# A change to a kernel

A Trainium2 kernel in raw Bass. Each change is traced through the code before it is run; then its result is given, and at the end why.

## The inputs

From the reference program:

~~~python
kernel_name = 'mk_seq_postln_d1_jaxref_r4_9fa705'
~~~

The reference program's inputs, by name, type and shape:

~~~text
L0_attn_x: float32 [8, 1024, 256]
L0_attn_w_qkv: float32 [768, 256]
L0_attn_b_qkv: float32 [768]
L0_attn_w_lepe: float32 [256, 1, 3]
L0_attn_b_lepe: float32 [256]
L0_ffn_k0: bool [512, 1024]
L0_ffn_k1: bool [1024, 1024]
L0_ffn_k2: bool [1024, 256]
L0_ffn_s0: float32 []
L0_ffn_s1: float32 []
L0_ffn_s2: float32 []
~~~

## The kernel

This version passes the check below. Parts that the changes do not touch are left out, as marked.

~~~python
from contextlib import ExitStack
import numpy as np
import concourse.bass as bass
from concourse import mybir
ALU = mybir.AluOpType
ACT = mybir.ActivationFunctionType
AXIS_XY = mybir.AxisListType.XY
AXIS_X = mybir.AxisListType.X
F32 = mybir.dt.float32
I32 = mybir.dt.int32
F16 = mybir.dt.float16
U8 = mybir.dt.uint8
P = 128
NB, N, C = 8, 1024, 256
H, D = 16, 16
F = 1024
T = N // P
KC = C // P
KF = F // P
PAIRS = H // 2
RING = 4
LEAD = 4
PARTS = 2
ROWS = P // 2
STACK = 3 * D
LIMIT_SCALE = 2.0 ** 12
MAX_ONES = 2.0 ** 15
# ... lines 28 to 32 left out
SPLIT_OPS = 12
START_OPS = (8, 10, 12, 14)
SUM_OPS = 2
# ... lines 36 to 42 stand in the diff
NORMALISE_STEPS = (2 * T + 7, 6 * T + 1)
LOAD = 16 * 8
PROJ = ("qA", "qB", "kA", "kB")
def b_units(kind):
    if kind == "first":
        return [("V", 0), ("V", 1)]
    if kind == "start":
        return [*(("proj", ct) for ct in range(4)), ("scale", 0), ("V", 0), ("scale", 1), ("V", 1)]
    proj = kind not in ("last", "end")
    l0 = lambda th: [("L0", th, u) for u in range(4)]
    l1 = lambda th: [("L1", th, u) for u in range(4)]
    order = [("hT", 0), ("hT", 1), ("proj", 0), ("proj", 1), *l0(0), ("scale", 0), *l1(0),
             ("proj", 2), ("proj", 3), *l0(1), ("scale", 1), ("L2", 0), *l1(1), ("V", 0), ("V", 1), ("L2", 1)]
    return [u for u in order if proj or u[0] not in ("proj", "scale", "V")]
EARLY_PAIR = 1
EARLY_UNITS = [*(("proj", ct) for ct in range(4)), ("scale", 0), ("scale", 1)]
def has_scores(kind, j, kt):
    return kind != "last" or (j + 1) * T + kt + LEAD < PAIRS * T
def has_max_rows(kind, j):
    return kind != "last" or j < PAIRS - 1
def o_rows_pair(kind, j, kt):
    if kt == 2 and j != PAIRS // 2 and not (j == 0 and kind == "first"):
        return j - 1
    return None
def plan_units(kind):
    def attention(units):
# ... lines 69 to 75 stand in the diff
    def stage_b(extra=(), which=None):
        n = 0
        for i, u in enumerate(which or b_units(kind)):
            yield u, ((0, 1), (2, 3), (4, 5))[n % 3]
            n += 1
            if i == 1:
                yield from ((x, (6,)) for x in extra)
    if kind == "start":
        scores = [("S", -1, v, h) for v in range(T + LEAD) for h in range(2)]
        scores.insert(2 * (T + 1), ("max rows", -1))
        return [*stage_b(), *attention(scores)]
    if kind == "end":
        return [(("O rows", -1), (6,)), *stage_b()]
    units = []
    for first in (0, PAIRS // 2):
# ... lines 91 to 109 left out
READERS = {"S": ("dve", "dve"), "T": ("act", "act"), "proj": ("act", "act"), "hT": ("act", "dve"),
           "L0": ("act", "dve"), "L1": ("act", "dve"), "L2": ("dve", "dve"), "V": ("dve", "dve"),
           "O rows": ("dve", "dve"), "max rows": ("dve", "dve"), "scale": ("dve", "dve")}
class Units:
    BANKS = 7
    def __init__(self, psum, full, free):
        self.psum, self.full, self.free = psum, full, free
        self.bank, self.nth, self.before, self.total = {}, {}, {}, {}
        left = {}
        for kind, previous in (("start", None), ("first", "start"), ("mid", "first"), ("last", "mid"),
# ... lines 120 to 122 left out
            waited = {"act": -NB * N, "dve": -NB * N}
            for u, banks in plan_units(kind):
                first, last = READERS[u[0]]
# ... lines 126 to 150 left out
    def half(self, kind, unit, i):
        return self.psum[:, self.bank[kind, unit][i], :]
# ... lines 153 to 159 left out
    def wait_free(self, eng, kind, b, unit, source=None):
# ... lines 161 to 164 left out
        for e, n in need.items():
            wait(eng, self.free[e], self.count(kind, b, ("free", e), n))
    def wait_full(self, eng, kind, b, unit):
        e = READERS[unit[0]][0]
        wait(eng, self.full[e], self.count(kind, b, ("full", e), self.nth[kind, unit][0]))
    def wait_read(self, eng, kind, b, unit):
        e = READERS[unit[0]][1]
        wait(eng, self.free[e], self.count(kind, b, ("free", e), self.nth[kind, unit][1]))
    def wait_previous_read(self, eng, kind, b, e):
        wait(eng, self.free[e], self.count(kind, b, ("free", e), 0))
def wait(eng, sem, value):
    if isinstance(value, int) and value <= 0:
        return
    eng.wait_ge(sem, value)
def wait_apart(eng, sem, value, long_over):
    if not isinstance(value, int):
        value = eng.to_reg(value)
    eng.wait_ge(*long_over)
    eng.wait_ge(sem, value)
# ... lines 184 to 188 left out
def build(nc, x, xT, wT, b_qk, b_v, w_lepe, b_lepe, cos, sin, k0, k1, k2, s0, s1, s2, out):
    with ExitStack() as ctx:
        def sb(name, shape, dt):
            return ctx.enter_context(nc.sbuf_tensor(name, shape, dt))
        def sem(name):
            return ctx.enter_context(nc.semaphore(name))
# ... lines 195 to 204 left out
        probs = sb("probs", [P, 4, N], F32)
        wT_sb = sb("wT_sb", [P, KC, 3 * C], F32)
        w0 = sb("w0", [P, KC, F], F16)
        w1 = sb("w1", [P, KF, F], F16)
        w2 = sb("w2", [P, KF, C], F16)
# ... lines 210 to 212 left out
        parts = sb("parts", [P, PARTS, N], F16)
        hT = sb("hT", [P, 2, KC, N], F16)
        h0T = sb("h0T", [P, 2, KF, N // 2], F16)
        h1T = sb("h1T", [P, 2, KF, N // 2], F16)
# ... lines 217 to 223 stand in the diff
        part_sum = sb("part_sum", [P, 2], F32)
        masked_sum = sb("masked_sum", [P, 2, H], F32)
        bound = sb("bound", [P, 2, H], F32)
        bound_pow2 = sb("bound_pow2", [P, 2, H], F32)
        bound_own = sb("bound_own", [P, 2, H], F32)
        bound_row = sb("bound_row", [P, 2], F32)
        in_scale = sb("in_scale", [P, 2], F32)
# ... lines 231 to 238 stand in the diff
        var_eps = sb("var_eps", [P, T], F32)
        neg_mean = sb("neg_mean", [P, T], F32)
# ... lines 241 to 250 left out
        parts_b = hT[:].rearrange("p a k n -> p (a k n)")[:, 0:PARTS * N]\
# ... lines 252 to 258 left out
        o_bank = ctx.enter_context(nc.psum_tensor("o_bank", [P, 512], F32))
# ... lines 260 to 271 left out
        stack_loaded = [sem(f"stack_loaded{i}") for i in range(RING)]
        max_loaded = sem("max_loaded")
# ... lines 274 to 276 left out
        pool_setup = sem("pool_setup")
        dve_setup = sem("dve_setup")
        weights_ready = sem("weights_ready")
        max_split = sem("max_split")
        head_summed = sem("head_summed")
        scale_made = sem("scale_made")
        exp_scale_taken = sem("exp_scale_taken")
        pv_done = sem("pv_done")
        o_copied = sem("o_copied")
        v_copied = sem("v_copied")
# ... lines 287 to 292 left out
        ln_stats = sem("ln_stats")
# ... lines 294 to 296 left out
        units = Units(unit_banks, unit_full, unit_free)
# ... lines 298 to 308 left out
        def _(sp):
            def load_stacks(b, j):
                r = j % RING
                for h in range(2):
                    cols = slice((2 * j + h) * N, (2 * j + h + 1) * N)
                    hi, lo_end, row = slice(0, D), 2 * D, h * ROWS
                    sp.dma_start(q_stack[row:row + lo_end, r], q_rows[b, 0:lo_end, cols]).then_inc(stack_loaded[r], 16)
                    sp.dma_start(q_stack[row + lo_end:row + STACK, r], q_rows[b, hi, cols]).then_inc(stack_loaded[r], 16)
                    sp.dma_start(k_stack[row:row + D, r], k_rows[b, hi, cols]).then_inc(stack_loaded[r], 16)
                    sp.dma_start(k_stack[row + D:row + STACK, r], k_rows[b, 0:lo_end, cols])\
                      .then_inc(stack_loaded[r], 16)
            def load_max(kind, b, j):
# ... lines 321 to 329 stand in the diff
                sp.dma_start(v_ext[0:P - 1, T + 1, :], v_ext[1:P, 1, :]).then_inc(edges_loaded, 16)
            def store_out(m):
# ... lines 332 to 356 left out
            sp.wait_ge(pool_setup, 6)
# ... lines 358 to 387 left out
            sp.wait_ge(out_stored, 16 * (NB + 1))
        @block.tensor
        def _(pe):
            def score_half(unit, j, t, h, half):
                r, row = j % RING, h * ROWS
# ... lines 393 to 396 left out
            def score_T_half(kind, b, j, kt, h, half):
                r, row, end = j % RING, h * ROWS, h * ROWS + STACK + PARTS
# ... lines 399 to 403 left out
            def score_pair(kind, b, j, kt, h, ahead):
                unit = ("S", j, kt, h)
                for half in range(2):
                    if ahead is not None:
                        if half == 0:
                            units.wait_free(pe, kind, b, unit)
                        last = score_half((kind, unit), ahead // T, ahead % T, h, half)
                        if half == 1:
                            last.then_inc(units.full_sem(unit), 1)
                    score_T_half(kind, b, j, kt, 1 - h, half)
            def start_scores(v):
                pair = [("S", -1, v, h) for h in range(2)]
                for h in range(2):
                    units.wait_free(pe, "start", 0, pair[h])
                for half in range(2):
                    for h in range(2):
                        last = score_half(("start", pair[h]), v // T, v % T, h, half)
                        if half == 1:
                            last.then_inc(units.full_sem(pair[h]), 1)
# ... lines 423 to 454 stand in the diff
                pe.wait_ge(o_copied, b * PAIRS + (j + 1))
                units.wait_free(pe, kind, b, unit)
                for blk in range(4):
                    last = nc.tensor.transpose(units.half(kind, unit, 0)[:, blk * P:(blk + 1) * P],
                                               o_sb[:, blk * P:(blk + 1) * P], ident[:])
                last.then_inc(units.full_sem(unit), 1)
            def project(kind, b, ct):
                unit = ("proj", ct)
                units.wait_free(pe, kind, b, unit)
                for half in range(2):
                    for kc in range(KC):
                        last = nc.tensor.matmul(units.half(kind, unit, half),
# ... lines 467 to 469 left out
                last.then_inc(units.full_sem(unit), 1)
            def project_v(kind, b, half):
                unit = ("V", half)
                units.wait_free(pe, kind, b, unit)
                for t in range(4):
                    for kc in range(KC):
                        col = (4 * half + t) * P
                        last = nc.tensor.matmul(units.half(kind, unit, t // 2)[:, t % 2 * C:(t % 2 + 1) * C], xT_sb[:, kc, col:col + P],
                                                wT_sb[:, kc, 2 * C:3 * C], start=kc == 0, stop=kc == KC - 1)
                last.then_inc(units.full_sem(unit), 1)
            def transpose_h(kind, b, kc):
                unit = ("hT", kc)
                units.wait_free(pe, kind, b, unit)
                for t in range(T):
                    last = nc.tensor.transpose(units.half(kind, unit, t // 4)[:, t % 4 * P:(t % 4 + 1) * P], hres[:, t, kc * P:(kc + 1) * P], ident[:])
                last.then_inc(units.full_sem(unit), 1)
            def hidden(kind, b, layer, th, u):
                unit = (layer, th, u)
                tiles = KC if layer == "L0" else KF
                for k in range(tiles):
# ... lines 490 to 494 left out
                    for i in range(2):
                        m = (2 * u + i) * P
                        for part in range(2):
# ... lines 498 to 501 left out
                            last = nc.tensor.matmul(units.half(kind, unit, i), w, a,
                                                    start=k == 0 and part == 0,
                                                    stop=k == tiles - 1 and part == 1)
                last.then_inc(units.full_sem(unit), 1)
            def ffn_out(kind, b, th):
                unit = ("L2", th)
                units.wait_free(pe, kind, b, unit, ("L1", th, 3))
                for t in range(4):
                    for k in range(KF):
                        for part in range(2):
                            last = nc.tensor.matmul(units.half(kind, unit, t // 2)[:, t % 2 * C:(t % 2 + 1) * C],
# ... lines 513 to 515 left out
                last.then_inc(units.full_sem(unit), 1)
            def stage_b(kind, b, after_unit, which=None):
                for n, unit in enumerate(which or b_units(kind)):
                    if unit == ("hT", 0):
                        pe.wait_ge(ln_done, b * (2 * T) - T)
                    if unit == ("proj", 0):
                        pe.wait_ge(xT_loaded, b * 16 + 32 if kind != "start" else 16)
                    if unit == ("proj", 2) and kind == "start":
                        pe.wait_ge(w_kv_loaded, 16)
                    if unit[0] == "proj":
                        project(kind, b, unit[1])
                    elif unit[0] == "V":
                        project_v(kind, b, unit[1])
                    elif unit[0] == "scale":
                        head_bounds(kind, b, unit[1])
                    elif unit[0] == "hT":
                        transpose_h(kind, b, unit[1])
                    elif unit[0] == "L2":
                        ffn_out(kind, b, unit[1])
                    else:
                        hidden(kind, b, *unit)
                    if n in after_unit:
                        after_unit[n]()
            def stack_uses(b, j):
                return (b * (PAIRS // RING) + (j // RING + 1)) * LOAD
            pe.wait_ge(w_q_loaded, 16)
            stage_b("start", 0, {})
            for v in range(T + LEAD):
                j = v // T
# ... lines 545 to 551 stand in the diff
                for j in range(PAIRS):
# ... lines 553 to 559 stand in the diff
                        if kt == 0:
                            pe.wait_ge(max_loaded, b * (PAIRS * MAX_LOAD) + (j + 1) * MAX_LOAD)
                        if ahead % T == 0 and has_scores(kind, j, kt):
                            n = ahead // T
# ... lines 564 to 579 stand in the diff
        def _(act):
# ... lines 581 to 593 stand in the diff
                nc.scalar.activation(o_sb[:], o_bank[:], ACT.Copy).then_inc(o_copied, 1)
            def wait_o_rows(kind, b, j):
# ... lines 596 to 602 stand in the diff
            def next_v(kind, b, j):
                n = j + RING
                if n < PAIRS:
                    copy_v(b, n)
                elif kind != "last":
                    if j == RING:
                        units.wait_read(act, kind, b, ("V", 1))
                    copy_v(b + 1, n - PAIRS)
            def elu_inputs(kind, b, ct):
# ... lines 612 to 615 left out
                if ct % 2 == 0 and kind == "first":
                    act.wait_ge(start_split, START_OPS[-1])
                elif ct % 2 == 0 and kind == "mid":
                    act.wait_ge(split_done, b * (2 * SPLIT_OPS) + ct // 2 * SPLIT_OPS)
                exp_out, relu_out = (work_of(kind, ct // 2)[:, 2 * (ct % 2) + i].rearrange("p (a n) -> p a n", a=2)
                                     for i in range(2))
                nc.scalar.activation(exp_out, units.both(kind, unit), ACT.Exp, bias=bias_qk[:, ct:ct + 1])
# ... lines 623 to 633 stand in the diff
                if unit[0] == "hT":
                    ins = nc.scalar.activation(hT[:, 0, unit[1], :].rearrange("p (a n) -> p a n", a=2), s,
                                               ACT.Copy, scale=H_SCALE)
# ... lines 637 to 641 left out
            def stage_b(kind, b, after_unit, which=None):
                for n, unit in enumerate(which or b_units(kind)):
                    if unit[0] == "proj":
                        elu_inputs(kind, b, unit[1])
                    elif unit[0] in ("hT", "L0", "L1"):
                        high_part(kind, b, unit)
                    if n in after_unit:
                        after_unit[n]()
            def normalise(m2, which, t):
                if t == 0:
                    act.wait_ge(ln_scale, (m2 + which + 1) * 3)
# ... lines 653 to 655 left out
            stage_b("start", 0, {})
            act.wait_ge(pool_setup, 4)
            units.wait_read(act, "start", 0, ("V", 1))
# ... lines 659 to 674 stand in the diff
                            next_v(kind, b, j - 1)
                        for which, start in enumerate(NORMALISE_STEPS):
                            if kind != "first" and 0 <= j * T + kt - start < T:
                                normalise(b * 2 - 2, which, j * T + kt - start)
            over_batches(act, iteration)
            copy_o("end", NB, -1)
            for t in range(T // 2):
                normalise(2 * NB - 2, 0, t)
            stage_b("end", NB, {})
            for t in range(T // 2):
                normalise(2 * NB - 2, 1, t)
        @block.vector
        def _(dve):
            def row_max(kind, b, unit, parity, t, h):
# ... lines 689 to 708 stand in the diff
                units.wait_full(dve, kind, b, unit)
                o = units.half(kind, unit, 0).rearrange("p (g c) -> p g c", c=32)
                nc.vector.reciprocal(rden[:], o[:, :, D]).then_inc(reciprocal_done, 1)
                dve.wait_ge(reciprocal_done, b * PAIRS + (j + 1))
                if pair == 0:
                    wait(dve, sum_ready, b)
                nc.vector.tensor_tensor(attn[:, :, 2 * D * pair:2 * D * (pair + 1)]
                                        .rearrange("p t (h d) -> p t h d", d=D),
                                        o[:, :, 0:D].rearrange("p (t h) d -> p t h d", h=2),
# ... lines 718 to 726 stand in the diff
                nc.vector.scalar_tensor_tensor(w[:, c], w[:, c], 1.0, w[:, c + 1], ALU.min, ALU.add)\
                  .then_inc(elu_done, 1)
            def sum_heads(batch, w):
# ... lines 730 to 733 left out
                nc.vector.tensor_scalar(masked_sum[:, w, :], head_mask[:], part_sum[:, w:w + 1], None, ALU.mult)\
                  .then_inc(head_summed, 1)
            def make_scale(kind, b, w):
                unit = ("scale", w)
                batch = 0 if kind == "start" else b + 1
                n = batch * BATCH_SCALE_OPS + w * SCALE_OPS
# ... lines 740 to 743 left out
                nc.vector.tensor_scalar(bound_pow2[:, w, :].bitcast(I32), bound[:, w, :].bitcast(I32), 0x7F800000, None,
                                        ALU.bitwise_and).then_inc(scale_made, 1)
                dve.wait_ge(scale_made, n + 1)
                nc.vector.scalar_tensor_tensor(bound_own[:, w, :], bound_pow2[:, w, :], 1.0 / LIMIT_SCALE, head_mask[:],
                                               ALU.mult, ALU.mult).then_inc(scale_made, 1)
                dve.wait_ge(scale_made, n + 2)
                nc.vector.reduce_sum(bound_row[:, w:w + 1], bound_own[:, w, :], AXIS_X).then_inc(scale_made, 1)
                dve.wait_ge(scale_made, n + 3)
                nc.vector.reciprocal(in_scale[:, w:w + 1], bound_row[:, w:w + 1]).then_inc(scale_made, 1)
                dve.wait_ge(scale_made, n + 4)
                if w == 1:
                    wait(dve, exp_scale_taken, batch)
                    nc.vector.scalar_tensor_tensor(exp_scales[:], bound_pow2[:, 0, :],
                                                   float(D) ** -0.5 / LIMIT_SCALE ** 2, bound_pow2[:, 1, :],
                                                   ALU.mult, ALU.mult).then_inc(scale_made, 1)
# ... lines 759 to 770 left out
            def v_out(kind, b, half):
                unit = ("V", half)
                units.wait_full(dve, kind, b, unit)
                if half == 0 and kind != "start":
                    dve.wait_ge(v_copied, b * PAIRS + PAIRS)
# ... lines 776 to 780 left out
            def ffn_residual(kind, b, th):
# ... lines 782 to 784 left out
                nc.vector.scalar_tensor_tensor(h, units.both(kind, unit).rearrange("p a (t c) -> p a t c", c=C),
                                               out_scale, h, ALU.mult, ALU.add).then_inc(units.free_sem(unit), 1)
            def stage_b(kind, b, after_unit, which=None):
                n = 0
                for i, unit in enumerate(which or b_units(kind)):
                    if unit[0] == "V":
                        v_out(kind, b, unit[1])
                    elif unit[0] == "L2":
                        ffn_residual(kind, b, unit[1])
                    elif unit[0] == "proj":
                        elu(kind, b, unit)
                        if unit[1] % 2 == 1:
                            sum_heads(b + 1, unit[1] // 2)
                    elif unit[0] == "scale":
                        make_scale(kind, b, unit[1])
                    else:
                        low_part(kind, b, unit, n)
                        n += 1
                    if i in after_unit:
                        after_unit[i]()
            def ln_tile(m2, which, t):
                nc.vector.bn_stats(stats[:, t, :], hres[:, t, :]).then_inc(ln_stats, 1)
# ... lines 807 to 813 stand in the diff
                scale = in_scale[:, which:which + 1]
                if i >= 2:
                    dve.wait_ge(start_written[i % 2], 16)
                nc.vector.tensor_scalar(dst[:, 0], src, scale, None, ALU.mult).then_inc(start_split, 1)
                dve.wait_ge(start_split, n + 1)
                nc.vector.scalar_tensor_tensor(dst[:, 1], src, scale, dst[:, 0], ALU.mult, ALU.subtract)\
                  .then_inc(start_split, 1)
# ... lines 821 to 830 stand in the diff
            dve.wait_ge(rows_loaded, 7 * 16)
            dve.wait_ge(elu_done, 2)
# ... lines 833 to 849 left out
            dve.wait_ge(start_rotated, 6)
            split_start(1, work_k[:, 1], parts_b, 3)
# ... lines 852 to 862 stand in the diff
                steps[0] += 1
                ins.then_inc(weights_ready, 1)
                dve.wait_ge(weights_ready, steps[0])
            then(nc.vector.tensor_scalar(s_sign[:], s_in[:], 0.0, 2.0, ALU.is_ge, ALU.mult))
            then(nc.vector.tensor_scalar(s_sign[:], s_sign[:], -1.0, None, ALU.add))
            then(nc.vector.tensor_scalar(s_work[:, 0:1], s_sign[:, 0:1], 2.0 * Y0_SCALE / H_SCALE, None, ALU.mult))
            then(nc.vector.tensor_scalar(s_work[:, 1:2], s_sign[:, 1:2], 2.0 * Y1_SCALE / Y0_SCALE, None, ALU.mult))
            then(nc.vector.tensor_scalar(s_work[:, 2:3], s_work[:, 1:2], -0.5, None, ALU.mult))
            then(nc.vector.tensor_tensor(s_work[:, 3:4], s_in[:, 0:1], s_sign[:, 0:1], ALU.mult))
            then(nc.vector.tensor_tensor(s_work[:, 4:5], s_in[:, 1:2], s_sign[:, 1:2], ALU.mult))
            then(nc.vector.tensor_tensor(s_work[:, 3:4], s_work[:, 3:4], s_work[:, 4:5], ALU.mult))
            then(nc.vector.scalar_tensor_tensor(out_scale, s_work[:, 3:4], 4.0 / Y1_SCALE, s_in[:, 2:3],
                                                ALU.mult, ALU.mult))
            def weights(i):
                if i == 0:
                    then(nc.vector.tensor_tensor(w0[:], k0_u8[:, 0:KC], k0_u8[:, KC:2 * KC], ALU.subtract))
                    then(nc.vector.tensor_scalar(w0[:], w0[:], s_work[:, 0:1], None, ALU.mult))
                elif i <= 4:
                    k = slice(2 * i - 2, 2 * i)
                    then(nc.vector.tensor_scalar(w1[:, k], k1_u8[:, k], s_work[:, 1:2], s_work[:, 2:3],
                                                 ALU.mult, ALU.add))
                else:
                    then(nc.vector.tensor_scalar(w2[:], k2_u8, 2.0, -1.0, ALU.mult, ALU.add))
            def iteration(kind, b):
                for j in range(PAIRS):
                    if kind == "first" and j == EARLY_PAIR:
                        stage_b(kind, b, {}, EARLY_UNITS)
                    if j == PAIRS // 2:
# ... lines 891 to 907 stand in the diff
                                normalise_o(kind, b, j - 1, j - 1)
                        if kind == "first" and j == 0 and kt < 6:
                            weights(kt)
                        for which in range(2):
                            if kind != "first" and j * T + kt in STATS_STEPS[which]:
                                t = STATS_STEPS[which].index(j * T + kt)
                                if t == 0 and which == 0:
                                    dve.wait_ge(sum_ready, b)
                                elif t == 0:
# ... lines 917 to 922 stand in the diff
            def normalise(which):
                dve.wait_ge(ln_scale, (2 * NB - 2 + which + 1) * 3)
                for t in tiles(1):
                    nc.vector.tensor_scalar(hres[:, t, :], hres[:, t, :], rstd[:, t:t + 1], shift[:, t:t + 1],
                                            ALU.mult, ALU.add).then_inc(ln_done, 1)
            def stats_half(which, half):
                for t in tiles(half):
                    ln_tile(2 * NB - 2, which, t)
            units.wait_read(dve, "end", NB, ("O rows", -1))
            dve.wait_ge(lepe_done, NB * LEPE_OPS)
            dve.wait_ge(out_stored, NB * 16)
            for half in range(2):
                rows = slice(tiles(half).start, tiles(half).stop)
                nc.vector.tensor_tensor(hres[:, rows, :], attn[:, rows, :], base[:, rows, :], ALU.add)\
                  .then_inc(sum_ready, 1)
            for half in range(2):
                dve.wait_ge(sum_ready, NB + half)
                stats_half(0, half)
            normalise(0)
            def first_half():
                units.wait_read(dve, "end", NB, ("L2", 0))
                stats_half(1, 0)
            stage_b("end", NB, {b_units("end").index(("L1", 1, 3)): first_half})
            units.wait_read(dve, "end", NB, ("L2", 1))
# ... lines 947 to 949 left out
        def _(pool):
            combine = nc.gpsimd.tensor_tensor
            def rotate_and_split(kind, b, batch, which):
# ... lines 953 to 955 left out
                one = ln_consts[:, 0, 3:4].to_broadcast([P, N])
                scale = in_scale[:, which:which + 1].to_broadcast([P, N])
                n = [0]
                def step(ins, before_dma=False):
                    n[0] += 1
                    ins.then_inc(split_done, 1)
                    if before_dma:
                        wait_apart(pool, split_done, g + n[0], (pool_setup, 4))
# ... lines 964 to 966 left out
                pool.wait_ge(scale_made, batch * BATCH_SCALE_OPS + which * SCALE_OPS + SCALE_OPS)
# ... lines 968 to 977 left out
            def lepe(b):
                n = [0]
                tmp = work[:, 0:2].rearrange("p a (t c) -> p (a t) c", c=C)
                row = lambda i: lepe_rows[:, i].unsqueeze(1).to_broadcast([P, T, C])
# ... lines 982 to 991 left out
            def add_attention(kind, b):
                units.wait_read(pool, kind, b, ("O rows", -1))
                pool.wait_ge(out_stored, b * 16)
                combine(hres[:], attn[:], base[:], ALU.add).then_inc(sum_ready, 1)
            def ln_scales(m2, which):
                g = m2 + which
                pool.wait_ge(ln_stats, g * LN_OPS + LN_OPS)
# ... lines 999 to 1004 left out
                nc.gpsimd.tensor_tensor(shift[:], neg_mean[:], rstd[:], ALU.mult).then_inc(ln_scale, 1)
            pool.dma_start(base[:], x[0]).then_inc(x_loaded, 16)
            nc.gpsimd.memset(neg_mean[:], 0.0).then_inc(out_stored, 16)
            nc.gpsimd.memset(v_pair[:], 0.0).then_inc(pool_setup, 1)
            nc.gpsimd.memset(ident[:], 0.0).then_inc(pool_setup, 1)
# ... lines 1010 to 1013 left out
            pool.wait_ge(pool_setup, 2)
            nc.gpsimd.memset(v_pair[:, :, :, :, D:D + 1], 1.0).then_inc(pool_setup, 1)
            nc.gpsimd.affine_select(out=ident[:], in_=ident[:], compare_op=ALU.not_equal, fill=1.0, base=0,
                                    pattern=[[-1, P]], channel_multiplier=1).then_inc(pool_setup, 1)
            pool.wait_ge(pool_setup, 4)
            nc.gpsimd.memset(k_stack[P // 4:P // 2, :, :], MAX_ONES).then_inc(pool_setup, 1)
            nc.gpsimd.memset(k_stack[3 * P // 4:P, :, :], MAX_ONES).then_inc(pool_setup, 1)
            pool.wait_ge(pool_setup, 6)
# ... lines 1022 to 1029 left out
            def iteration(kind, b):
                if kind != "first":
                    add_attention(kind, b)
                    wait_apart(pool, sum_ready, b, (pool_setup, 4))
# ... lines 1034 to 1045 left out
def kernel(**inputs):
# ... lines 1047 to 1053 left out
    rows = np.concatenate([order, 2 * C + np.arange(C)])
# ... lines 1055 to 1085 left out
~~~

## The check

Each version is built for the chip and then run in the instruction-level simulator with its race detector on. The run must end, and the outputs must be finite and agree with the reference within bounds. A version can fail by a data race, a semaphore race, a deadlock, NaN or inf, wrong values, a read of memory that it has not written, or a refusal by the build. The simulator fills memory that was never written with NaN and refuses most reads of bytes that still belong to an earlier tile.

## Change 1, to the kernel above

~~~diff
--- before.py
+++ after.py
@@ -36,7 +36,6 @@
 SCALE_OPS = 4
 BATCH_SCALE_OPS = 2 * SCALE_OPS + 1
 LEPE_OPS = 7
-MAX_OPS = 2
 MAX_LOAD = 16 * 2 * PARTS
 LN_OPS = 2 * T
 STATS_STEPS = ((6, 7, 11, 13, 14, 15, 19, 21), (35, 37, 38, 39, 43, 45, 46, 47))
@@ -69,7 +68,7 @@
         double, single = [(0, 1), (2, 3)], [(4,), (5,), (6,)]
         used = {2: 0, 1: 0}
         for u in units:
-            n = 2 if u[0] == "S" else 1
+            n = 1 if u[0] == "T" else 2
             ring = double if n == 2 else single
             yield u, ring[used[n] % len(ring)]
             used[n] += 1
@@ -217,7 +216,6 @@
         o_sb = sb("o_sb", [P, 512], F32)
         lepe_rows = sb("lepe_rows", [P, 5, C], F32)
         ident = sb("ident", [P, P], F32)
-        ident16 = sb("ident16", [P, P], F16)
         ones = sb("ones", [P, P], F32)
         head_mask = sb("head_mask", [P, H], F32)
         relu_sum = sb("relu_sum", [P, 4], F32)
@@ -231,8 +229,7 @@
         exp_scales = sb("exp_scales", [P, H], F32)
         bias_qk = sb("bias_qk", [P, 4], F32)
         maxima = sb("maxima", [P, 2, 2 * T], F32)
-        max_parts = sb("max_parts", [P, P], F16)
-        max_rows = sb("max_rows", [P, P], F16)
+        max_rows = sb("max_rows", [2 * T, PARTS, P], F16)
         rden = sb("rden", [P, 2 * T], F32)
         stats = sb("stats", [P, T, 6], F32)
         moments = sb("moments", [P, T, 2], F32)
@@ -321,9 +318,9 @@
                 units.wait_read(sp, kind, b, ("max rows", j))
                 for h in range(2):
                     for p in range(PARTS):
-                        row, at = h * ROWS + STACK + p, (h * PARTS + p) * T
+                        row = h * ROWS + STACK + p
                         sp.dma_start(q_stack[row:row + 1, (j + 1) % RING].rearrange("o (t q) -> o t q", q=P),
-                                     max_rows[at:at + T, :]).then_inc(max_loaded, 16)
+                                     max_rows[h * T:(h + 1) * T, p, :]).then_inc(max_loaded, 16)
             def load_edges(kind, b):
                 units.wait_read(sp, kind, b, ("V", 1))
                 sp.dma_start(v_ext[1:P, 0, :], v_ext[0:P - 1, T, :]).then_inc(edges_loaded, 16)
@@ -423,32 +420,38 @@
             def head_bounds(kind, b, w):
                 unit = ("scale", w)
                 batch = 0 if kind == "start" else b + 1
-                pe.wait_ge(dve_setup, 4)
+                pe.wait_ge(dve_setup, 2)
                 wait(pe, head_summed, (batch * 2 + w + 1) * SUM_OPS)
                 units.wait_free(pe, kind, b, unit)
                 nc.tensor.matmul(units.half(kind, unit, 0)[:, 0:H], ones[:], masked_sum[:, w, :], start=True, stop=True)\
                   .then_inc(units.full_sem(unit), 1)
-            def weighted_v(kind, b, j, kt):
-                if kt == 0:
+            def weighted_v(kind, b, j, kt, half):
+                if kt == 0 and half == 0:
                     wait(pe, v_copied, b * PAIRS + (j + 1))
                     wait(pe, o_copied, b * PAIRS + j)
                 if j < 0:
                     units.wait_previous_read(pe, kind, b, "act")
                 else:
-                    units.wait_read(pe, kind, b, ("T", j, kt, 0, 1))
+                    units.wait_read(pe, kind, b, ("T", j, kt, 0, half))
                 for parity in range(2):
                     for h in range(2):
                         g = 2 * parity + h
-                        p = probs[:, 2 * (kt % 2) + h].rearrange("p (b f q) -> p b f q", f=2, q=P)
-                        o = o_bank[32 * g:32 * g + 32, :].rearrange("p (b q) -> p b q", q=P)
+                        p = probs[:, 2 * (kt % 2) + h, half * 512:(half + 1) * 512].rearrange("p (b f q) -> p b f q", f=2, q=P)
+                        o = o_bank[32 * g:32 * g + 32, half * 256:(half + 1) * 256].rearrange("p (b q) -> p b q", q=P)
                         last = nc.tensor.matmul(o, v_pair[:, j % RING, kt, h, :], p[:, :, parity, :],
-                                                start=kt == 0, stop=kt == T - 1, skip_group_check=True)
+                                                start=kt == 0 and half == 0, stop=kt == T - 1, skip_group_check=True)
                 last.then_inc(pv_done, 1)
+            def weighted_v_before(kind, b, j, kt, h):
+                if kt > 0:
+                    weighted_v(kind, b, j, kt - 1, h)
+                elif h == 0 and j != PAIRS // 2 and not (j == 0 and kind == "first"):
+                    for half in range(2):
+                        weighted_v(kind, b, j - 1, T - 1, half)
             def max_rows_T(kind, b, j):
                 unit = ("max rows", j)
-                wait(pe, max_split, b * (PAIRS * MAX_OPS) + (j + 2) * MAX_OPS)
+                units.wait_read(pe, kind, b, ("S", j, 3 if j >= 0 else T - 1, 1))
                 units.wait_free(pe, kind, b, unit)
-                nc.tensor.transpose(units.half(kind, unit, 0).bitcast(F16)[:, 0:P], max_parts[:], ident16[:])\
+                nc.tensor.transpose(units.half(kind, unit, 0)[0:2 * T, 0:P], maxima[:, (j + 1) % 2], ident[:])\
                   .then_inc(units.full_sem(unit), 1)
             def o_rows(kind, b, j):
                 unit = ("O rows", j)
@@ -545,7 +548,7 @@
                 if v % T == 0:
                     pe.wait_ge(stack_loaded[j], stack_uses(0, j))
                 if v == T + 1:
-                    pe.wait_ge(dve_setup, 4)
+                    pe.wait_ge(dve_setup, 2)
                     max_rows_T("start", 0, -1)
                 start_scores(v)
             def iteration(kind, b):
@@ -553,7 +556,7 @@
                     if kind == "first" and j == EARLY_PAIR:
                         stage_b(kind, b, {}, EARLY_UNITS)
                     if j == PAIRS // 2:
-                        stage_b(kind, b, {0: lambda: weighted_v(kind, b, j - 1, T - 1),
+                        stage_b(kind, b, {0: lambda: [weighted_v(kind, b, j - 1, T - 1, half) for half in range(2)],
                                           1: lambda: o_rows(kind, b, j - 1)})
                     for kt in range(T):
                         ahead = j * T + kt + T + LEAD
@@ -564,16 +567,14 @@
                             pe.wait_ge(stack_loaded[n % RING], stack_uses(b, n))
                         for h in range(2):
                             score_pair(kind, b, j, kt, h, ahead if has_scores(kind, j, kt) else None)
+                            weighted_v_before(kind, b, j, kt, h)
                         if o_rows_pair(kind, j, kt) is not None:
                             o_rows(kind, b, j - 1)
                         if kt == 5 and has_max_rows(kind, j):
                             max_rows_T(kind, b, j)
-                        if kt > 0:
-                            weighted_v(kind, b, j, kt - 1)
-                        elif j != PAIRS // 2 and not (j == 0 and kind == "first"):
-                            weighted_v(kind, b, j - 1, T - 1)
             over_batches(pe, iteration)
-            weighted_v("end", NB, -1, T - 1)
+            for half in range(2):
+                weighted_v("end", NB, -1, T - 1, half)
             o_rows("end", NB, -1)
             stage_b("end", NB, {})
         @block.scalar
@@ -581,13 +582,13 @@
             def exp_probs(kind, b, j, kt, h, half):
                 unit = ("T", j, kt, h, half)
                 units.wait_full(act, kind, b, unit)
-                if h == 1 and half == 0:
-                    wait(act, pv_done, b * (PAIRS * T) + (j * T + kt - 1))
+                if h == 1:
+                    wait(act, pv_done, 2 * (b * (PAIRS * T) + (j * T + kt - 1)) - 1 + half)
                 nc.scalar.activation(probs[:, 2 * (kt % 2) + h, half * 512:(half + 1) * 512],
                                      units.half(kind, unit, 0), ACT.Exp, scale=exp_regs[2 * j + h])\
                   .then_inc(units.free_sem(unit), 1)
             def copy_o(kind, b, j):
-                act.wait_ge(pv_done, b * (PAIRS * T) + (j + 1) * T)
+                act.wait_ge(pv_done, 2 * (b * (PAIRS * T) + (j + 1) * T))
                 before = b * PAIRS + j
                 if not (isinstance(before, int) and before == 0):
                     wait_o_rows(kind, b, j)
@@ -596,7 +597,7 @@
                 act.wait_ge(reciprocal_done, b * PAIRS + j)
             def copy_v(b, j):
                 if not (isinstance(b, int) and b == 0 and j < RING):
-                    act.wait_ge(pv_done, b * (PAIRS * T) + (j - RING + 1) * T)
+                    act.wait_ge(pv_done, 2 * (b * (PAIRS * T) + (j - RING + 1) * T))
                 nc.scalar.activation(v_pair[:, j % RING, :, :, 0:D],
                                      v_ext[:, 1:T + 1, 2 * D * j:2 * D * (j + 1)]
                                      .rearrange("p t (h d) -> p t h d", d=D), ACT.Copy).then_inc(v_copied, 1)
@@ -623,11 +624,13 @@
                 nc.scalar.activation(relu_out, units.both(kind, unit), ACT.Relu, bias=bias_qk[:, ct:ct + 1],
                                      accum_out=relu_sum[:, ct:ct + 1]).then_inc(units.free_sem(unit), 1)
             exp_regs = [act.alloc_register(f"exp_scale_{h}") for h in range(H)]
-            def take_exp_scale(b):
-                wait_apart(act, scale_made, b * BATCH_SCALE_OPS + BATCH_SCALE_OPS, (pool_setup, 4))
-                for h in range(H):
+            def load_exp_scales(b, part):
+                if part == 0:
+                    wait_apart(act, scale_made, (b + 1) * BATCH_SCALE_OPS, (pool_setup, 4))
+                for h in range(part * H // 2, (part + 1) * H // 2):
                     last = act.reg_load(exp_regs[h], exp_scales[0:1, h:h + 1].bitcast(I32))
-                last.then_inc(exp_scale_taken, 1)
+                if part == 1:
+                    last.then_inc(exp_scale_taken, 1)
             def high_part(kind, b, unit):
                 units.wait_full(act, kind, b, unit)
                 s = units.both(kind, unit)
@@ -659,16 +662,27 @@
             for j in range(RING):
                 copy_v(0, j)
             def iteration(kind, b):
-                take_exp_scale(b)
+                if kind == "first":
+                    load_exp_scales(0, 0)
+                    load_exp_scales(0, 1)
                 for j in range(PAIRS):
                     if kind == "first" and j == EARLY_PAIR:
                         stage_b(kind, b, {}, EARLY_UNITS)
                     if j == PAIRS // 2:
-                        stage_b(kind, b, {0: lambda: [copy_o(kind, b, j - 1), next_v(kind, b, j - 1)]})
+                        if kind != "first":
+                            load_exp_scales(b, 1)
+                        after = {0: lambda: [copy_o(kind, b, j - 1), next_v(kind, b, j - 1)]}
+                        if kind != "last":
+                            at = b_units(kind).index(("L1", 1, 3)) if kind == "mid" else 1
+                            after[at] = lambda: load_exp_scales(b + 1, 0)
+                        stage_b(kind, b, after)
                     for kt in range(T):
+                        copies_o = kt == 0 and j != PAIRS // 2 and not (j == 0 and kind == "first")
                         for h in (1, 0):
                             for half in range(2):
                                 exp_probs(kind, b, j, kt, h, half)
+                            if copies_o and h == 1:
+                                copy_o(kind, b, j - 1)
                         if kt == 3 and j == 0 and kind != "first":
                             copy_v(b, RING - 1)
                         elif kt == 3 and j not in (0, PAIRS // 2):
@@ -689,20 +703,14 @@
                 units.wait_full(dve, kind, b, unit)
                 nc.vector.reduce_max(maxima[:, parity, h * T + t:h * T + t + 1], units.both(kind, unit), AXIS_XY)\
                   .then_inc(units.free_sem(unit), 1)
-            def split_max(kind, b, j, last_unit):
-                units.wait_read(dve, kind, b, last_unit)
-                n = b * (PAIRS * MAX_OPS) + (j + 1) * MAX_OPS
-                m = maxima[:, (j + 1) % 2].rearrange("q (h t) -> q h t", t=T)
-                part = [max_parts[:, 0:2 * PARTS * T].rearrange("q (h p t) -> q h p t", h=2, t=T)[:, :, p] for p in range(PARTS)]
-                nc.vector.tensor_scalar(part[0], m, -1.0 / MAX_ONES, None, ALU.mult).then_inc(max_split, 1)
-                dve.wait_ge(max_split, n + 1)
-                nc.vector.scalar_tensor_tensor(part[1], m, -1.0 / MAX_ONES, part[0], ALU.mult, ALU.subtract)\
-                  .then_inc(max_split, 1)
-            def copy_max_rows(kind, b, j):
+            def split_max_rows(kind, b, j):
                 unit = ("max rows", j)
                 units.wait_full(dve, kind, b, unit)
                 wait(dve, max_loaded, b * (PAIRS * MAX_LOAD) + (j + 1) * MAX_LOAD)
-                nc.vector.tensor_copy(max_rows[:], units.half(kind, unit, 0).bitcast(F16)[:, 0:P])\
+                m = units.half(kind, unit, 0)[0:2 * T, 0:P]
+                nc.vector.tensor_scalar(max_rows[:, 0], m, -1.0 / MAX_ONES, None, ALU.mult).then_inc(max_split, 1)
+                dve.wait_ge(max_split, b * PAIRS + (j + 2))
+                nc.vector.scalar_tensor_tensor(max_rows[:, 1], m, -1.0 / MAX_ONES, max_rows[:, 0], ALU.mult, ALU.subtract)\
                   .then_inc(units.free_sem(unit), 1)
             def normalise_o(kind, b, j, pair):
                 unit = ("O rows", j)
@@ -718,9 +726,6 @@
                                         rden[:].rearrange("p (t h) -> p t h", h=2).unsqueeze(3)
                                         .to_broadcast([P, T, 2, D]), ALU.mult)\
                   .then_inc(units.free_sem(unit), 1)
-            def copy_o(b, j):
-                dve.wait_ge(pv_done, b * (PAIRS * T) + (j + 1) * T)
-                nc.vector.tensor_copy(o_sb[:], o_bank[:]).then_inc(o_copied, 1)
             def elu(kind, b, unit):
                 units.wait_read(dve, kind, b, unit)
                 w, c = work_of(kind, unit[1] // 2), 2 * (unit[1] % 2)
@@ -807,7 +812,7 @@
                 if t == T - 1:
                     for i in range(T):
                         if i == 0:
-                            wait_apart(dve, ln_stats, (m2 + which) * LN_OPS + T, (dve_setup, 4))
+                            wait_apart(dve, ln_stats, (m2 + which) * LN_OPS + T, (dve_setup, 2))
                         nc.vector.bn_aggr(moments[:, i, :], stats[:, i, :]).then_inc(ln_stats, 1)
             def split_start(which, src, dst, i):
                 n = START_OPS[i] - 2
@@ -821,10 +826,8 @@
                 dve.wait_ge(start_split, n + 2)
             dve.wait_ge(pool_setup, 4)
             nc.vector.reduce_sum(head_mask[:], ident[:].rearrange("p (i h) -> p h i", h=H), AXIS_X).then_inc(dve_setup, 1)
-            nc.vector.tensor_copy(ident16[:], ident[:]).then_inc(dve_setup, 1)
-            nc.vector.memset(max_parts[:], 0.0).then_inc(dve_setup, 1)
             nc.vector.memset(ones[:], 1.0).then_inc(dve_setup, 1)
-            dve.wait_ge(dve_setup, 4)
+            dve.wait_ge(dve_setup, 2)
             for ct in range(2):
                 elu("start", 0, ("proj", ct))
             sum_heads(0, 0)
@@ -852,11 +855,9 @@
             v_out("start", 0, 1)
             for v in range(T + LEAD):
                 if v == T + 1:
-                    copy_max_rows("start", 0, -1)
+                    split_max_rows("start", 0, -1)
                 for h in range(2):
                     row_max("start", 0, ("S", -1, v, h), v // T, v % T, h)
-                if v == T - 1:
-                    split_max("start", 0, -1, ("S", -1, v, 1))
             dve.wait_ge(k_loaded, 6 * 16)
             steps = [0]
             def then(ins):
@@ -891,17 +892,11 @@
                         stage_b(kind, b, {1: lambda: normalise_o(kind, b, j - 1, j - 1)})
                     for kt in range(T):
                         ahead = j * T + kt + T + LEAD
-                        if kt == 4 and has_max_rows(kind, j):
-                            split_max(kind, b, j, ("S", j, 3, 1))
                         for h in range(2):
                             if has_scores(kind, j, kt):
                                 row_max(kind, b, ("S", j, kt, h), (ahead // T) % 2, ahead % T, h)
                             if h == 1 and kt == 5 and has_max_rows(kind, j):
-                                copy_max_rows(kind, b, j)
-                            if h == 1 and kt == 0 and j == 0 and kind != "first":
-                                copy_o(b, -1)
-                            elif h == 1 and kt == 0 and j not in (0, PAIRS // 2):
-                                copy_o(b, j - 1)
+                                split_max_rows(kind, b, j)
                             if h == 1 and kt == 2 and j == 0 and kind != "first":
                                 normalise_o(kind, b, -1, PAIRS - 1)
                             elif h == 1 and kt == 2 and j not in (0, PAIRS // 2):
@@ -917,6 +912,7 @@
                                     units.wait_read(dve, kind, b, ("L2", 1))
                                 ln_tile(b * 2 - 2, which, t)
             over_batches(dve, iteration)
+            units.wait_read(dve, "last", NB - 1, ("O rows", PAIRS - 2))
             normalise_o("end", NB, -1, PAIRS - 1)
             def tiles(half):
                 return range(half * T // 2, (half + 1) * T // 2)
~~~

### Trace

1. Hunks in order.
- `MAX_OPS` goes.
- Attention units other than "T" use the double ring (0,1),(2,3).
- `ident16` and `max_parts` go; `max_rows` becomes F16 `[16, 2, 128]`, and `load_max` indexes it by partition `h*T`.
- `dve_setup` waits drop from 4 to 2.
- `weighted_v` splits into halves, `pv_done` counts 2 per kt, and a helper places the calls.
- `max_rows_T` transposes fp32 `maxima` directly.
- ACT pv waits are rescaled, exp scale loads split in two, and `copy_o` is wholly on ACT.
- DVE loses `split_max` and its `copy_o`, gains `split_max_rows`, and waits before the last `normalise_o`.

2. `dve_setup`. The increments left are `reduce_sum(head_mask...)` and `memset(ones...)`, two in all. Each printed wait asks 2: `head_bounds`, the start loop, `ln_tile`, the DVE itself. Both producers follow `dve.wait_ge(pool_setup, 4)`, so PE also sees `ident` complete. Any use inside omitted lines cannot be seen.

3. The ring. Does the start order deadlock? "max rows" sits at index 18, after v=8. S(8) takes (0,1),(2,3); max rows takes (0,1); S(9,0) takes (2,3); S(9,1) takes (0,1). PE issues `max_rows_T` before `start_scores(9)`, which waits for both banks; DVE runs row_max 8, then `split_max_rows`, then row_max 9. The transpose needs S(-1,7,1), read earlier, and banks (0,1), freed by row_max of S(8,0), which DVE runs before `split_max_rows`, so there is no cycle. In the main loop at kt=2, say S(2,0) has A and S(2,1) B: O rows has A, S(3,0) B, S(3,1) A. S(3,1) waits for `normalise_o`, which DVE issues after row_max(2,1) and before row_max(3,0). For pair 0 it waits `sum_ready` b, from `add_attention`, which needs pair 7 of the previous batch, normalised at j=0 kt=2, and stores issued a batch earlier. No return path to PE's S(3,1).

4. The transpose. `maxima[:, (j+1) % 2]` is [128,16] fp32 and `ident` [128,128] fp32; the output `half(...)[0:16, 0:128]` is fp32 in PSUM, 512 B in one bank. Are all 16 columns written? For j=-1, parity 0 is filled by v=0..7, and the wait is on S(-1,7,1). For j>=0, unit S(j,3,1) has ahead = 8j+15 = 8(j+1)+7, the last tile of pair j+1, parity (j+1)%2. Last kind, j=6, kt=3: 48+3+12=63 < 64, so that unit exists. Column h*T+t becomes partition h*8+t, which is what `max_rows[h * T:(h + 1) * T, p, :]` loads.

5. Can row_max overwrite `maxima` under the transpose? Parity (j+1)%2 is next written for pair j+3, at step j+1, kt=4. DVE has by then waited for the max rows unit full in `split_max_rows`, an increment attached to the transpose. That wait orders the reuse.

6. `split_max_rows`. Count: start, j=-1, gives 1 = 0+(-1+2). b=0, j=0..7 gives 2..9; b=1, j=0 wants 8+2=10. Exactly one increment per call. The second op has one PSUM input and one SBUF F16 input, all at partition 0, legal for VectorE. Both F16 outputs go to SBUF. The earlier DMA read of `max_rows` is covered by `wait(dve, max_loaded, ...)`; the DMA waits for the free increment on the second op, which itself waited for the first.

7. `weighted_v` halves. Half 0 reads probs columns 0..511 as b=2,f=2,q=128 and writes o_bank columns 0..255; half 1 takes the rest. `start=kt == 0 and half == 0`: does half 1 accumulate on stale data? Each g is a separate 32-partition quadrant. The Trainium skill's PSUM page says first_mm clears bits over the whole 2 KiB bank on the quadrants written, and a later matmul without it overwrites where bits are clear. All four quadrants get a start at half 0, so half 1 overwrites at kt=0 and adds afterwards.

8. Probs reuse. After step s half x, pv_done is 2s+1+x. Writing step s overwrites step s-2, needing 2(s-2)+1+half = 2s-3+half. The wait is 2(s-1)-1+half, equal. s=2 gives 1 and 2; s=1 is not positive for int b and is skipped. The h=0 exps follow h=1 half 1 on ACT, whose wait already covers both halves. Reading: `("T", j, kt, 0, half)` is read after h=1's two exps, since ACT runs `for h in (1, 0)`; thus all inputs of that half exist.

9. PE against ACT. Per step T order is A=(1,0), B=(1,1), C=(0,0), D=(0,1) on three banks. T(s,A) needs T(s-1,B), T(s,B) needs T(s-1,C), T(s,C) needs T(s-1,D), T(s,D) needs T(s,A). exp(s,A) and exp(s,B) need PV of step s-2, issued during step s-1. At kt=0, PE does A and B of s, then both halves of s-1, which need only exps of s-1. ACT does exps A and B, then `copy_o(j-1)` waiting 2*8j. No loop arises.

10. `copy_o` on ACT. It needs `reciprocal_done` b*8+j for pair j, which shows the earlier o_rows transposes finished with `o_sb`. For j=-1 in batch b it asks 8b-1, reached by pair 6 of batch b-1. PE's next write to o_bank is kt=0 half 0 of the new pair, issued at kt=1, after `wait(pe, o_copied, b * PAIRS + j)`; half 1 follows that wait. At j=4, stage_b's unit 0 hooks run PV and the copy in matching places. `copy_v` values are doubled consistently.

11. DVE rden reuse. With DVE's copy gone, does something order one reciprocal after the previous multiply? In the loop, PE's S(3,1) waits for O rows to be freed, and later PE full increments carry that to DVE. O rows 5 in "last" is at j=6 kt=2, followed by S(6,3,1). O rows 6 at j=7 has no later S; the new `units.wait_read(dve, "last", NB - 1, ("O rows", PAIRS - 2))` closes exactly that one.

12. Exp scales. First loads both parts: scale_made 9, taken 1. EARLY_UNITS makes batch 1 after `wait(dve, exp_scale_taken, 1)`. At j=4, first loads registers 0..7 for batch 1 after scale_made 18; registers 8..15 remain batch 0's for pairs 4..7. Mid b, j=4: part 1 of b is loaded before stage_b, taken becomes b+1, DVE's make_scale w=1 for batch b+1 may then write, and part 0 of b+1 is loaded after L1,1,3, past ("scale",1) in DVE's order. Last loads only part 1. Since part 1 is read before the increment that frees the table, no stale scale is used.

13. End. `weighted_v("end", NB, -1, T - 1, half)` brings pv_done to 1024, and `copy_o("end")` asks 2*(8*64)=1024. It reads `v_pair` slot 3, pair 7's.

14. Weighing: no failure was found. Left-out users of `dve_setup`, and the expression form `2 * (b * ...)`, are the remaining doubts. The riskiest new access is half 1's write of o_bank at kt=0 without start, closed by half 0's start in each of the four quadrants. Next is the rden reuse at the end, closed by the added wait. The forecast is a pass.

Verdict before the run: it passes the check (chance of passing: 85 in 100).

### Result

The version passed the check. It also gave the right result on a Trainium2 chip.

## Why change 1 passed

A near version failed with a data race:

~~~text
PsumBankConflict: PSUM bank conflict (core 0): Activation READ(o_bank) and the earlier PE WRITE(o_bank) both use PSUM bank 7, partitions 0-31, and nothing orders them: the earlier instruction is PE instruction #235 and engine Activation is only synchronized with PE instructions through #232.
Prior Instruction I-937 :  PE Matmult wait:S[unit_read_by_act]>=36 out=[dt.float32@o_bank_set+256:[[512, 32], [1, 256]]] in=[dt.float32@probs_set+2560:[[4096, 128], [256, 2], [1, 128]], dt.float32@v_pair_set+448:[[2048, 128], [1, 32]]] start_tensor_calc=False stop_tensor_calc=True tile_size=(128, 32) tile_position=(0, 0) 
[cut]
~~~

From that version to this one (the hunks that bear on the fault; 12 others are left out):

~~~diff
--- before.py
+++ after.py
@@ -430,8 +427,7 @@
                   .then_inc(units.full_sem(unit), 1)
             def weighted_v(kind, b, j, kt, half):
-                if kt == 0:
-                    if half == 0:
-                        wait(pe, v_copied, b * PAIRS + (j + 1))
-                    wait(pe, o_copied, 2 * (b * PAIRS + j) - 1 + half)
+                if kt == 0 and half == 0:
+                    wait(pe, v_copied, b * PAIRS + (j + 1))
+                    wait(pe, o_copied, b * PAIRS + j)
                 if j < 0:
                     units.wait_previous_read(pe, kind, b, "act")
@@ -444,20 +440,21 @@
                         o = o_bank[32 * g:32 * g + 32, half * 256:(half + 1) * 256].rearrange("p (b q) -> p b q", q=P)
                         last = nc.tensor.matmul(o, v_pair[:, j % RING, kt, h, :], p[:, :, parity, :],
-                                                start=kt == 0, stop=kt == T - 1, skip_group_check=True)
+                                                start=kt == 0 and half == 0, stop=kt == T - 1, skip_group_check=True)
                 last.then_inc(pv_done, 1)
-            def weighted_v_before(kind, b, j, kt, half):
+            def weighted_v_before(kind, b, j, kt, h):
                 if kt > 0:
-                    weighted_v(kind, b, j, kt - 1, half)
-                elif j != PAIRS // 2 and not (j == 0 and kind == "first"):
-                    weighted_v(kind, b, j - 1, T - 1, half)
+                    weighted_v(kind, b, j, kt - 1, h)
+                elif h == 0 and j != PAIRS // 2 and not (j == 0 and kind == "first"):
+                    for half in range(2):
+                        weighted_v(kind, b, j - 1, T - 1, half)
             def max_rows_T(kind, b, j):
                 unit = ("max rows", j)
-                wait(pe, max_split, b * (PAIRS * MAX_OPS) + (j + 2) * MAX_OPS)
+                units.wait_read(pe, kind, b, ("S", j, 3 if j >= 0 else T - 1, 1))
                 units.wait_free(pe, kind, b, unit)
-                nc.tensor.transpose(units.half(kind, unit, 0).bitcast(F16)[:, 0:P], max_parts[:], ident16[:])\
+                nc.tensor.transpose(units.half(kind, unit, 0)[0:2 * T, 0:P], maxima[:, (j + 1) % 2], ident[:])\
                   .then_inc(units.full_sem(unit), 1)
             def o_rows(kind, b, j):
                 unit = ("O rows", j)
-                pe.wait_ge(o_copied, 2 * (b * PAIRS + (j + 1)))
+                pe.wait_ge(o_copied, b * PAIRS + (j + 1))
                 units.wait_free(pe, kind, b, unit)
                 for blk in range(4):
@@ -591,11 +588,10 @@
                                      units.half(kind, unit, 0), ACT.Exp, scale=exp_regs[2 * j + h])\
                   .then_inc(units.free_sem(unit), 1)
-            def copy_o(kind, b, j, half):
-                act.wait_ge(pv_done, 2 * (b * (PAIRS * T) + (j + 1) * T) - 1 + half)
+            def copy_o(kind, b, j):
+                act.wait_ge(pv_done, 2 * (b * (PAIRS * T) + (j + 1) * T))
                 before = b * PAIRS + j
-                if half == 0 and not (isinstance(before, int) and before == 0):
+                if not (isinstance(before, int) and before == 0):
                     wait_o_rows(kind, b, j)
-                cols = slice(half * 256, (half + 1) * 256)
-                nc.scalar.activation(o_sb[:, cols], o_bank[:, cols], ACT.Copy).then_inc(o_copied, 1)
+                nc.scalar.activation(o_sb[:], o_bank[:], ACT.Copy).then_inc(o_copied, 1)
             def wait_o_rows(kind, b, j):
                 act.wait_ge(reciprocal_done, b * PAIRS + j)
@@ -669,10 +665,12 @@
                 if kind == "first":
                     load_exp_scales(0, 0)
+                    load_exp_scales(0, 1)
                 for j in range(PAIRS):
                     if kind == "first" and j == EARLY_PAIR:
                         stage_b(kind, b, {}, EARLY_UNITS)
                     if j == PAIRS // 2:
-                        load_exp_scales(b, 1)
-                        after = {0: lambda: [copy_o(kind, b, j - 1, half) for half in range(2)] + [next_v(kind, b, j - 1)]}
+                        if kind != "first":
+                            load_exp_scales(b, 1)
+                        after = {0: lambda: [copy_o(kind, b, j - 1), next_v(kind, b, j - 1)]}
                         if kind != "last":
                             at = b_units(kind).index(("L1", 1, 3)) if kind == "mid" else 1
@@ -684,6 +682,6 @@
                             for half in range(2):
                                 exp_probs(kind, b, j, kt, h, half)
-                                if copies_o and h == 0:
-                                    copy_o(kind, b, j - 1, half)
+                            if copies_o and h == 1:
+                                copy_o(kind, b, j - 1)
                         if kt == 3 and j == 0 and kind != "first":
                             copy_v(b, RING - 1)
@@ -694,6 +692,5 @@
                                 normalise(b * 2 - 2, which, j * T + kt - start)
             over_batches(act, iteration)
-            for half in range(2):
-                copy_o("end", NB, -1, half)
+            copy_o("end", NB, -1)
             for t in range(T // 2):
                 normalise(2 * NB - 2, 0, t)
~~~

Splitting `weighted_v` by column half gives no second bank: `o_bank` is one 2 KiB bank, and a half covers all four quadrants. The PSUM page states the rule: different engines must be kept apart by bank and quadrant, not by address.

The version holds because `copy_o` starts only at `act.wait_ge(pv_done, 2 * (b * (PAIRS * T) + (j + 1) * T))`, after both halves of the last tile. PE writes again only after `wait(pe, o_copied, b * PAIRS + j)`, ahead of both halves.

The near version waited for `2 * (b * (PAIRS * T) + (j + 1) * T) - 1 + half` and copied one half at a time. At half 0, the count proves only half 0 finished. The message shows exactly that. The PE write at `o_bank_set+256` is half 1. `v_pair_set+448` is 7*64, so kt=7, h=0, slot 0. `probs_set+2560` is 2*1024+512. Activation was synchronized only through #232 when it read bank 7, while #235 was unordered.

The near version's `2 * (b * PAIRS + j) - 1 + half` in `weighted_v` likely opened the reverse overlap too. Its `start=kt == 0` on half 1 would clear half 0's bits, so kt=1 would overwrite half 0's first sum.

The trace in hindsight. The forecast was right. Steps 9 and 10 decide it: the copy waits for 2*8j in batch 0, and PE's next write follows `o_copied`. They do not say that the halves share a bank, so the conflict is closed without being named; step 14 ranks the start flag first instead. Step 7's flag argument is sound and matters for values.

Recounted: `pv_done` 2s-3+half for probs reuse, `max_split` 1, 2 to 9, then 10, and 1024 at the end all agree.

Steps 3 and 11 rest partly on left-out plan lines for the ring order. The pass settles step 14's doubts about unseen `dve_setup` users and the doubled wait expressions, as far as this run goes.

To carry over. When accumulation into one PSUM bank is split by columns, check that another engine's copy waits for every part's last write, and that the next writes wait for the whole copy, because ordering goes by bank and quadrant.
